# A change to a kernel

A Trainium2 kernel in Tile for eight cores. Each change is traced through the code before it is run; then its result is given, and at the end why.

## The inputs

From the reference program:

~~~python
kernel_name = 'mk_xattn_seq_d1_seqx_r8_5d478d'
_drawn_inputs = setup_float32
def setup_float32(seed: int=0):
    np.random.seed(seed)
    _w = jnp.asarray
    def _rec_inputs():
        import jax
        import jax.numpy as jnp
        _rk = jax.random.key(0)
        x = -0.0002928 + 1 * jax.random.normal(jax.random.fold_in(_rk, 1), (1, 1024, 128), jnp.float32)
        _lenS = 1024 - jax.random.randint(jax.random.fold_in(_rk, 7), (1,), 0, max(1, 1024 // 4) + 1, jnp.int32)
        _lenS2 = 6404 - jax.random.randint(jax.random.fold_in(_rk, 8), (1,), 0, max(1, 6404 // 4) + 1, jnp.int32)
        _ctx_1024P = jax.random.normal(jax.random.fold_in(_rk, 11), (1, 16, 128), jnp.float32)
        _ctx_1024c = jax.random.dirichlet(jax.random.fold_in(_rk, 511), 0.3 * jnp.ones((16,), jnp.float32), (1, 6404))
        _ctx_1024t = jnp.einsum('bsk,bkd->bsd', _ctx_1024c, _ctx_1024P)
        _ctx_1024t = _ctx_1024t * jax.lax.rsqrt(jnp.mean(jnp.square(_ctx_1024t)) + 1e-12) * 0.953939
        ctx_1024 = -1.39393e-06 + 0.999914 * (_ctx_1024t + 0.3 * jax.random.normal(jax.random.fold_in(_rk, 611), (1, 6404, 128), jnp.float32))
        return (x, ctx_1024)
    x, ctx_1024 = _rec_inputs()
    def _L0_xattn_setup():
        import jax, jax.numpy as jnp
        import numpy as np
        N_HEADS, D_MODEL, D_K, D_V = (16, 128, 64, 64)
        B, S = (2, 256)
        key = jax.random.key(0)
        k = jax.random.split(key, 7)
        s = 1.0 / np.sqrt(D_MODEL)
        return {'input_Q': jax.random.normal(k[0], (B, S, D_MODEL), jnp.float32), 'input_K': jax.random.normal(k[1], (B, S, D_MODEL), jnp.float32), 'input_V': jax.random.normal(k[2], (B, S, D_MODEL), jnp.float32), 'W_Q': jax.random.normal(k[3], (D_MODEL, N_HEADS * D_K), jnp.float32) * s, 'W_K': jax.random.normal(k[4], (D_MODEL, N_HEADS * D_K), jnp.float32) * s, 'W_V': jax.random.normal(k[5], (D_MODEL, N_HEADS * D_V), jnp.float32) * s, 'W_O': jax.random.normal(k[6], (N_HEADS * D_V, D_MODEL), jnp.float32) * s}
    _L0_xattn_all = _L0_xattn_setup()
    _L0_xattn_in = {k: v for k, v in _L0_xattn_all.items() if k in ('W_Q', 'W_K', 'W_V', 'W_O')}
    del _L0_xattn_all
    return {'x': x, 'ctx_1024': ctx_1024, 'L0_xattn_W_Q': _L0_xattn_in['W_Q'], 'L0_xattn_W_K': _L0_xattn_in['W_K'], 'L0_xattn_W_V': _L0_xattn_in['W_V'], 'L0_xattn_W_O': _L0_xattn_in['W_O']}
def setup_float32(seed=0):
    import zlib
    import numpy as np
    out = dict(_drawn_inputs(seed))
    spreads = {}
    factors = {}
    for name, (base, spread) in spreads.items():
        noise = np.random.default_rng([zlib.crc32(name.encode()), seed]).standard_normal(out[name].shape)
        drawn = base * np.exp(spread * noise) if base else spread * noise
        out[name] = jnp.asarray(drawn.astype(out[name].dtype))
    for name, factor in factors.items():
        out[name] = (out[name] * factor).astype(out[name].dtype)
    return out
def setup_inputs():
    return {k: jnp.asarray(v).astype(jnp.bfloat16) for k, v in setup_float32(0).items()}
~~~

## The kernel

This version passes the check below.

~~~python
import contextlib
import concourse.bass as bass
import concourse.tile as tile
from concourse import mybir
from concourse.masks import make_identity
BF = mybir.dt.bfloat16
F32 = mybir.dt.float32
I32 = mybir.dt.int32
AF = mybir.ActivationFunctionType
ALU = mybir.AluOpType
ET = mybir.EngineType
NQ, D, NK = 1024, 128, 6404
NT = 50
NREM = NK - NT * 128
NJ = 8
CORES = [list(range(8))]
CHUNKS = [4] * 12 + [2]
STARTS = [sum(CHUNKS[:i]) for i in range(len(CHUNKS))]
QBS = [256, 256, 256, 128, 128]
NB = len(QBS)
L0 = 10
FLAG_B = 2
SAFE_SCORE = 64.0
BOUND_LIMIT = (8.0 * SAFE_SCORE) ** 2
SPLIT_A, SPLIT_B = [42, 43, 44, 45], [46, 47, 48, 49]
QOFF = [sum(QBS[:i]) for i in range(NB)]
def input_shard_spec():
    ax = ("core_a", "core_b", "hbm")
    return {
        "L0_xattn_W_Q": (None, ax),
        "L0_xattn_W_K": (None, ax),
        "L0_xattn_W_V": (None, ax),
    }
def where(t):
    for i in range(len(CHUNKS) - 1, -1, -1):
        if t >= STARTS[i]:
            return i, t - STARTS[i]
def group_len(b):
    return 2 if b == 0 else 768 // QBS[b]
def places(b, n):
    w = QBS[b]
    if n * w < 768:
        return [[(h, a * w) for h in range(2)] for a in range(n)]
    m = 512 // w
    return [[(h, a * w) if a < m else (2, (h * (n - m) + a - m) * w) for h in range(2)] for a in range(n)]
def groups_of(b):
    n = group_len(b)
    if b == 3:
        return [list(range(g, g + 6)) for g in range(0, 42, 6)] + [list(range(42, 46)), list(range(46, 50))]
    if b == NB - 1:
        return [list(range(g, g + 6)) for g in range(0, 42, 6)] + [SPLIT_A, SPLIT_B]
    return [list(range(g, min(g + n, NT))) for g in range(0, NT, n)]
def units(b, ts):
    if ts is SPLIT_A:
        u = []
        for a in range(4):
            u += [(ts[a], 0, 0, a * 128), (ts[a], 1, 1, a * 128)]
        return u + [(t, 0, 2, a * 128) for a, t in enumerate(SPLIT_B)]
    if ts is SPLIT_B:
        return [(t, 1, 0, a * 128) for a, t in enumerate(ts)]
    return [(t, h, *pl[h]) for t, pl in zip(ts, places(b, len(ts))) for h in range(2)]
def kernel(tc: tile.TileContext, ins: dict, outs: list) -> None:
    nc = tc.nc
    x_d = ins["x"][0]
    c_d = ins["ctx_1024"][0]
    out_d = outs[0][0]
    x_v = x_d.rearrange("(j p) d -> p j d", j=NJ)
    o_v = out_d.rearrange("(j p) d -> p j d", j=NJ)
    with contextlib.ExitStack() as es:
        cp = es.enter_context(tc.sbuf_pool(name="const", bufs=1))
        wp = es.enter_context(tc.sbuf_pool(name="work", bufs=14))
        ep = es.enter_context(tc.sbuf_pool(name="ep", bufs=2))
        pa = es.enter_context(tc.psum_pool(name="pacc", bufs=1))
        first_es, rest_es = contextlib.ExitStack(), contextlib.ExitStack()
        pm0 = first_es.enter_context(tc.psum_pool(name="pm0", bufs=1))
        pp0 = first_es.enter_context(tc.psum_pool(name="ps0", bufs=2))
        pools = {}
        es.enter_context(tc.manual_schedule(engines={ET.PE, ET.Activation, ET.DVE, ET.SP}))
        ident = cp.tile([128, 128], BF, name="ident")
        wq = cp.tile([128, 128], BF, name="wq")
        wk = cp.tile([128, 128], BF, name="wk")
        wv = cp.tile([128, 128], BF, name="wv")
        wo = cp.tile([128, 8, 128], BF, name="wo")
        x_sb = cp.tile([128, NJ, 128], BF, name="x_sb")
        xT0 = cp.tile([128, 256], BF, name="xT0")
        xT1 = cp.tile([128, 768], BF, name="xT1")
        qT0 = cp.tile([128, 256], BF, name="qT0")
        qT1 = cp.tile([128, 768], BF, name="qT1")
        ctail = cp.tile([128, NREM], BF, name="ctail")
        cT_t = [cp.tile([128, n, 128], BF, name=f"cT{i}") for i, n in enumerate(CHUNKS)]
        kT_t = [cp.tile([128, n, 128], BF, name=f"kT{i}") for i, n in enumerate(CHUNKS)]
        v_t = [cp.tile([128, n, 2, 65], BF, name=f"v{i}") for i, n in enumerate(CHUNKS)]
        warm = cp.tile([128, 1], F32, name="warm")
        wsrc = cp.tile([128, 512], BF, name="wsrc")
        zk = cp.tile([128, 184], BF, name="zk")
        crep = cp.tile([128, 32, NREM], BF, name="crep")
        vrep = cp.tile([64, 2, 65], BF, name="vrep")
        vmask = cp.tile([64, 16], BF, name="vmask")
        vl = cp.tile([64, 8, 2, 65], BF, name="vl")
        pls = [cp.tile([64, 128], BF, name=f"pl{i}") for i in range(2)]
        wid = [QBS[b] + (2 if b == FLAG_B else 0) for b in range(NB)]
        rbuf = [cp.tile([128, 8, wid[b]], BF, name=f"rbuf{b}") for b in range(NB)]
        sbuf = [cp.tile([128, wid[b]], BF, name=f"sbuf{b}") for b in range(NB)]
        sbuf4b = cp.tile([128, 128], BF, name="sbuf4b")
        wo1 = cp.tile([128, 128], BF, name="wo1")
        woc = cp.tile([128, 8, 128], BF, name="woc")
        xc = cp.tile([128, 2, 128], BF, name="xc")
        eps = cp.tile([128, 1], F32, name="eps")
        qz = cp.tile([128, 2, 768], BF, name="qz")
        bo = cp.tile([128, 128], BF, name="bo")
        ones = cp.tile([128, 128], BF, name="ones")
        ksum = cp.tile([128, len(CHUNKS) * 128 + 8], BF, name="ksum")
        qsq = cp.tile([128, 1024], BF, name="qsq")
        mxs = cp.tile([128, 6], F32, name="mxs")
        bnd = cp.tile([128, 2], F32, name="bnd")
        bad = cp.tile([128, 1], I32, name="bad")
        def q_ap(b):
            return qT0[:] if b == 0 else qT1[:, QOFF[b] - 256:QOFF[b] - 256 + QBS[b]]
        nc.gpsimd.dma_start(out=wk[:], in_=ins["L0_xattn_W_K"][:, :])
        make_identity(nc, ident[:])
        nc.scalar.dma_start(out=wq[:], in_=ins["L0_xattn_W_Q"][:, :])
        nc.scalar.dma_start(out=wv[:], in_=ins["L0_xattn_W_V"][:, :])
        nc.vector.memset(wsrc[:, 0:128], 0.0)
        nc.vector.memset(warm[:], 1.0)
        nc.vector.memset(wsrc[:, 128:512], 0.0)
        for i, n in enumerate(CHUNKS):
            nc.vector.memset(v_t[i][:, :, :, 64:65], 1.0)
        nc.scalar.preload_act_table_set("natural_log_exp_and_others")
        nc.scalar.activation(warm[:], warm[:], AF.Exp)
        hp0 = pa.tile([128, 512], F32, tag="acc1", name="hp0")
        def heat(n, cols=512, hp=None):
            hp = hp0 if hp is None else hp
            for _ in range(n):
                nc.tensor.matmul(hp[:, 0:cols], wsrc[:, 0:128], wsrc[:, 0:cols], start=True, stop=True)
        heat(19, 128)
        def load_c(i):
            n, s = CHUNKS[i], STARTS[i]
            cf = cT_t[i][:].rearrange("p t k -> p (t k)")
            nc.sync.dma_start_transpose(out=cf, in_=c_d[s * 128:(s + n) * 128, :])
        nc.sync.dma_start(out=x_sb[:, 0:2, :], in_=x_v[:, 0:2, :])
        for i in range(len(CHUNKS)):
            load_c(i)
            if i == 2:
                nc.sync.dma_start(out=x_sb[:, 2:4, :], in_=x_v[:, 2:4, :])
            if i == 8:
                nc.sync.dma_start(out=x_sb[:, 4:8, :], in_=x_v[:, 4:8, :])
        nc.sync.dma_start(out=wo[:], in_=ins["L0_xattn_W_O"].rearrange("(r p) d -> p r d", p=128))
        pid = nc.sync.partition_id()
        nc.sync.dma_start(out=wo1[:], in_=ins["L0_xattn_W_O"][bass.ds(pid * 128, 128), :])
        nc.gpsimd.memset(zk[:], 0.0)
        nc.gpsimd.memset(ones[:], 1.0)
        nc.gpsimd.memset(eps[:], 1e-5)
        nc.gpsimd.memset(qz[:], 0.0)
        nc.gpsimd.dma_start(out=ctail[:], in_=c_d[NK - NREM:NK, :].rearrange("k d -> d k"))
        nc.gpsimd.memset(bo[:], 0.0)
        nc.gpsimd.memset(bo[0:64, 0:64], 1.0)
        nc.gpsimd.memset(bo[64:128, 64:128], 1.0)
        nc.gpsimd.memset(vrep[:, :, 64:65], 1.0)
        nc.gpsimd.memset(vmask[:], 1.0)
        nc.gpsimd.affine_select(out=vmask[:], in_=vmask[:], pattern=[[-4, 16]], base=0,
                                channel_multiplier=1, compare_op=ALU.is_ge, fill=0.0)
        nc.gpsimd.affine_select(out=vmask[:], in_=vmask[:], pattern=[[4, 16]], base=3,
                                channel_multiplier=-1, compare_op=ALU.is_ge, fill=0.0)
        nc.gpsimd.tensor_copy(crep[:], ctail[:].unsqueeze(1).to_broadcast([128, 32, NREM]))
        def scratch(tag, dt=F32):
            return pm0.tile([128, 512], dt, tag=tag, name="scratch" + tag)
        def spare(tag, dt=F32):
            return pa.tile([128, 512], dt, tag=tag, name="spare" + tag)
        def score_tile(b):
            if b == 0:
                return pp0.tile([128, 2, 512], F32, tag="s", name="sp0")
            return pools["s"].tile([128, 3, 512], F32, tag="s", name="sp")
        def misc(b, name, dt=F32):
            return pa.tile([128, 512], dt, tag=f"acc{b % 2}", name=name)
        def x_rest(tile, lo):
            xp = tile
            for k in range(2):
                nc.tensor.transpose(xp[:, k * 128:(k + 1) * 128], x_sb[:, 2 + lo // 128 + k, :], ident[:])
            nc.vector.tensor_copy(xT1[:, lo:lo + 256], xp[:, 0:256])
        def q_rest(t, lo, hi):
            nc.tensor.matmul(t[:, 0:hi - lo], wq[:], xT1[:, lo:hi], start=True, stop=True)
            nc.vector.tensor_copy(qT1[:, lo:hi], t[:, 0:hi - lo])
            nc.gpsimd.tensor_copy(qz[0:64, 0, lo:hi], qT1[0:64, lo:hi])
            nc.gpsimd.tensor_copy(qz[64:128, 1, lo:hi], qT1[64:128, lo:hi])
        def k_part(sp, i, lo=0, hi=None, eng="dve"):
            hi = CHUNKS[i] if hi is None else hi
            kp = sp[:, 0:(hi - lo) * 128]
            nc.tensor.matmul(kp, wk[:], cT_t[i][:, lo:hi, :].rearrange("p t k -> p (t k)"), start=True, stop=True)
            kd = kT_t[i][:, lo:hi, :].rearrange("p t k -> p (t k)")
            if eng == "act":
                nc.scalar.copy(kd, kp)
            else:
                nc.vector.tensor_copy(kd, kp)
        def v_part(sp, i, lo=0, hi=None, eng="dve"):
            hi = CHUNKS[i] if hi is None else hi
            vp = sp[:, 0:(hi - lo) * 128].rearrange("p (t h d) -> p t h d", h=2, d=64)
            for t in range(lo, hi):
                nc.tensor.matmul(vp[:, t - lo], cT_t[i][:, t, :], wv[:], start=True, stop=True)
            if eng == "act":
                nc.scalar.copy(v_t[i][:, lo:hi, :, 0:64], vp)
            else:
                nc.vector.tensor_copy(v_t[i][:, lo:hi, :, 0:64], vp)
        def k_norms(i, e):
            n = CHUNKS[i]
            kf = kT_t[i][:].rearrange("p t k -> p (t k)")
            sq = ep.tile([128, 512], BF, tag="sq" if e is nc.vector else "sqp", name="sq")
            e.tensor_tensor(sq[:, 0:n * 128], kf, kf, ALU.mult)
            if n > 2:
                e.tensor_tensor(sq[:, 0:256], sq[:, 0:256], sq[:, 256:512], ALU.add)
            e.tensor_tensor(ksum[:, i * 128:(i + 1) * 128], sq[:, 0:128], sq[:, 128:256], ALU.add)
        def rest_norms():
            o = len(CHUNKS) * 128
            nc.gpsimd.tensor_tensor(ksum[:, o:o + 8], zk[:, 56:64], zk[:, 56:64], ALU.mult)
            nc.gpsimd.tensor_tensor(qsq[:, 0:256], qT0[:], qT0[:], ALU.mult)
            nc.gpsimd.tensor_tensor(qsq[:, 256:1024], qT1[:], qT1[:], ALU.mult)
        def norm_max(k):
            if k < 4:
                src = ksum[:, k * 418:(k + 1) * 418]
            else:
                src = qsq[:, (k - 4) * 512:(k - 3) * 512]
            w = src.shape[1]
            t = misc(2, "nrm")
            nc.tensor.matmul(t[:, 0:w], bo[:], src, start=True, stop=True)
            nc.vector.reduce_max(mxs[:, k:k + 1], t[:, 0:w], axis=mybir.AxisListType.X)
        def bound_flag():
            nc.vector.reduce_max(bnd[:, 0:1], mxs[:, 0:4], axis=mybir.AxisListType.X)
            nc.vector.reduce_max(bnd[:, 1:2], mxs[:, 4:6], axis=mybir.AxisListType.X)
            nc.vector.tensor_tensor(bnd[:, 0:1], bnd[:, 0:1], bnd[:, 1:2], ALU.mult)
            nc.vector.tensor_scalar(sbuf[FLAG_B][:, 256:257], bnd[:, 0:1], BOUND_LIMIT, None, ALU.is_le)
            nc.vector.tensor_scalar(sbuf[FLAG_B][:, 257:258], bnd[:, 0:1], BOUND_LIMIT, None, ALU.is_le)
        def all_flags():
            t = misc(3, "flg")
            nc.tensor.matmul(t[:, 0:8], ones[:], rbuf[FLAG_B][:, :, 256], start=True, stop=True)
            nc.vector.reduce_sum(bnd[:, 1:2], t[:, 0:8], axis=mybir.AxisListType.X)
            nc.vector.tensor_scalar(bad[:], bnd[:, 1:2], 1023.5, None, ALU.is_lt)
        def rem_a():
            t = spare("acc0")
            tk, tv = t[:, 128:128 + NREM], t[:, 0:128]
            nc.tensor.matmul(tk, wk[:], ctail[:], start=True, stop=True)
            nc.tensor.matmul(tv, crep[:].rearrange("p c k -> p (c k)"), wv[:], start=True, stop=True)
            nc.vector.tensor_copy(zk[0:64, 56:60], tk[0:64, :])
            nc.vector.tensor_copy(zk[64:128, 60:64], tk[64:128, :])
            nc.vector.tensor_copy(vrep[:, :, 0:64], tv[0:64, :].rearrange("p (h d) -> p h d", h=2))
            nc.gpsimd.tensor_tensor(vl[:], vrep[:].unsqueeze(1).to_broadcast([64, 8, 2, 65]),
                                    vmask[:].rearrange("p (j h) -> p j h", h=2).unsqueeze(3).to_broadcast([64, 8, 2, 65]),
                                    ALU.mult)
        def rem_b(k, step=0):
            if step == 0:
                rb["t"] = (spare("acc1") if k == 0 else misc(1, "rb"))[:, 0:128]
            t = rb["t"]
            last = 1 if k == 0 else NJ - 1
            for j in (2 * step + 2 * k, 2 * step + 2 * k + 1):
                q = qT0[:, j * 128:(j + 1) * 128] if j < 2 else qT1[:, (j - 2) * 128:(j - 1) * 128]
                nc.tensor.matmul(t, zk[:, 56 - 8 * j:184 - 8 * j], q, start=(j == 2 * k), stop=(j == last))
            if j == last:
                nc.scalar.activation(pls[k][:], t[0:64, :], AF.Exp, scale=0.125)
        rb = {}
        def qk(b, ts):
            n, w = len(ts), QBS[b]
            if b and "s" not in pools:
                first_es.close()
                pools["s"] = rest_es.enter_context(tc.psum_pool(name="ps", bufs=2, reuse_waits="tile"))
            sp = score_tile(b)
            q = q_ap(b)
            if ts is SPLIT_A or ts is SPLIT_B:
                for t, h, k, c in units(b, ts):
                    i, o = where(t)
                    nc.tensor.matmul(sp[:, k, c:c + w], kT_t[i][h * 64:(h + 1) * 64, o, :],
                                     q[h * 64:(h + 1) * 64, :], start=True, stop=True)
                p = wp.tile([128, 3, 512], BF, tag="p", name="p")
                nb = 3 if ts is SPLIT_A else 1
                nc.scalar.activation(p[:, 0:nb, :], sp[:, 0:nb, :], AF.Exp, scale=0.125)
                return p
            pl_ = places(b, n)
            for a, t in enumerate(ts):
                i, o = where(t)
                if pl_[a][0][0] == 2:
                    c, d = pl_[a][0][1], pl_[a][1][1]
                    r = sp[:, 2, :].rearrange("p (h x) -> p h x", h=2)
                    nc.tensor.matmul(r[:, :, c:c + w], kT_t[i][:, o, :],
                                     qz[:, :, QOFF[b] - 256:QOFF[b] - 256 + w], start=True, stop=True)
                    continue
                for h in range(2):
                    k, c = pl_[a][h]
                    nc.tensor.matmul(sp[:, k, c:c + w],
                                     kT_t[i][h * 64:(h + 1) * 64, o, :],
                                     q[h * 64:(h + 1) * 64, :],
                                     start=True, stop=True)
            p = wp.tile([128, 3, 512], BF, tag="p", name="p")
            if n * w < 768:
                nc.scalar.activation(p[:, 0:2, 0:n * w], sp[:, 0:2, 0:n * w], AF.Exp, scale=0.125)
            else:
                nc.scalar.activation(p[:], sp[:], AF.Exp, scale=0.125)
            return p
        def av(b, acc, ts, p):
            w = QBS[b]
            nq = w // 128
            pl_ = places(b, len(ts))
            for a, t in enumerate(ts):
                i, o = where(t)
                for h in range(2):
                    k, c = pl_[a][h]
                    for qt in range(nq):
                        r = h * nq + qt
                        for half in range(len(acc)):
                            rows = slice(half * 64, half * 64 + 64) if len(acc) == 2 else slice(0, 128)
                            nc.tensor.matmul(acc[half][:, r, :],
                                             p[rows, k, c + qt * 128:c + (qt + 1) * 128],
                                             v_t[i][rows, o, h, :],
                                             start=(t == 0 and r == 0), stop=(half == 1 and t == NT - 1),
                                             skip_group_check=True)
        def av_head(h, acc, ts, p):
            b = NB - 1
            for t, hh, k, c in units(b, ts):
                if hh != h:
                    continue
                i, o = where(t)
                nc.tensor.matmul(acc[:], p[:, k, c:c + 128], v_t[i][:, o, h, :],
                                 start=(t == 0), stop=(t == NT - 1), skip_group_check=True)
                if t == 0:
                    nc.tensor.matmul(acc[:], pls[1][:], vl[:, QOFF[b] // 128, h, :],
                                     start=False, stop=False, skip_group_check=True)
        def av_rem(b, acc):
            nq = QBS[b] // 128
            for h in range(2):
                for qt in range(nq):
                    j = QOFF[b] // 128 + qt
                    nc.tensor.matmul(acc[0][:, h * nq + qt, :], pls[min(b, 1)][:], vl[:, j, h, :],
                                     start=False, stop=True, skip_group_check=True)
        st8 = [dict() for _ in range(NB)]
        def fin_a(b, acc):
            nq = QBS[b] // 128
            if len(acc) == 2:
                a0 = ep.tile([128, 2 * nq, 65], F32, tag="a0", name="a0")
                nc.vector.tensor_copy(a0[:], acc[0][:])
                tot = ep.tile([128, 2 * nq, 65], F32, tag="tot", name="tot")
                nc.vector.tensor_tensor(tot[:], a0[:], acc[1][:], ALU.add)
            else:
                tot = acc[0]
            cx = ep.tile([128, nq, 2, 64], BF, tag="cx", name="cx")
            rl = ep.tile([128, 2 * nq, 1], F32, tag="rl", name="rl")
            nc.vector.reciprocal(rl[:], tot[:, :, 64:65])
            nc.vector.tensor_tensor(cx[:].rearrange("p q h d -> p h q d"),
                                    tot[:, :, 0:64].rearrange("p (h q) d -> p h q d", h=2),
                                    rl[:].rearrange("p (h q) o -> p h q o", h=2).to_broadcast([128, 2, nq, 64]),
                                    ALU.mult)
            st8[b]["cx"] = cx
        cx4 = cp.tile([128, 2, 64], BF, name="cx4")
        def fin_head(h, acc):
            rl = ep.tile([128, 1], F32, tag="rl4", name="rl4")
            nc.vector.reciprocal(rl[:], acc[:, 64:65])
            nc.vector.tensor_tensor(cx4[:, h, :], acc[:, 0:64], rl[:].to_broadcast([128, 64]), ALU.mult)
        def send_head(h):
            b, rows = NB - 1, slice(h * 64, h * 64 + 64)
            tp = pa.tile([128, 128], BF, tag=f"acc{1 - h}", name="cxt4")
            if h == 0:
                nc.tensor.transpose(tp[0:64, :], cx4[:, 0, :], ident[:])
            else:
                nc.tensor.transpose(tp[:], cx4[:].rearrange("p h d -> p (h d)"), ident[:])
            src = sbuf[b] if h == 0 else sbuf4b
            nc.vector.tensor_copy(src[rows, :], tp[rows, :])
            cc = coll["cc"]
            inc = cc.remote_dma_broadcast_einops(rbuf[b][rows], src[rows], remote_sem=cc.sems[b + h],
                                                 repeat="R p f -> S p R f", local_sem=cc.sems[NB + 1])
            cc.wait_inc(cc.sems[b + h], inc, acquire=[rbuf[b][rows]])
            if h == 1:
                cc.wait_inc(cc.sems[NB + 1], 2 * nc.gpsimd.remote_dma_broadcast_local_sem_inc,
                            acquire_for_writing=[sbuf[b][0:64], sbuf4b[64:128]], block_collective=True)
        coll = {}
        ces = contextlib.ExitStack()
        def fin_b(b):
            nq = QBS[b] // 128
            cx = st8[b]["cx"]
            tp = pa.tile([128, nq, 128], BF, tag=f"acc{(b + 1) % 2}", name="cxt")
            for q in range(nq):
                nc.tensor.transpose(tp[:, q, :], cx[:, q].rearrange("p h d -> p (h d)"), ident[:])
            if b >= 3:
                nc.vector.tensor_copy(sbuf[b][:], tp[:].rearrange("p q d -> p (q d)"))
                send(b)
            else:
                cxT = ep.tile([128, nq, 128], BF, tag="cxT", name="cxT")
                nc.vector.tensor_copy(cxT[:], tp[:])
                st8[b]["cxT"] = cxT
        def fin_c(b):
            cxT = st8[b]["cxT"]
            op = misc(b + 1, "op")
            for q in range(2):
                nc.tensor.matmul(op[:, q * 128:(q + 1) * 128], cxT[:, q, :], wo1[:], start=True, stop=True)
            nc.vector.tensor_copy(sbuf[b][:, 0:256], op[:, 0:256])
            send(b)
        def send(b):
            if b == 0:
                nc.gpsimd.tensor_copy(rbuf[0][:, 0, 0:QBS[0]], sbuf[0][:, 0:QBS[0]])
                coll["cc"] = ces.enter_context(
                    tc.collective(replica_groups=CORES, shared_outs=[r[:] for r in rbuf], sems=NB + 2))
            cc = coll["cc"]
            inc = cc.remote_dma_broadcast_einops(rbuf[b][:], sbuf[b][:], remote_sem=cc.sems[b],
                                                 repeat="R p f -> S p R f")
            cc.wait_inc(cc.sems[b], inc, acquire=[rbuf[b][:]])
        def project(yp, rb, w, q, start=True):
            for r in range(8):
                nc.tensor.matmul(yp, rb[:, r, q * 128:(q + 1) * 128], w[:, r, :],
                                 start=(start and r == 0), stop=(r == 7))
        def center(dst, src, n):
            ms = ep.tile([128, n, 1], F32, tag="ms", name="ms")
            nc.vector.reduce_sum(ms[:, :, 0], src, axis=mybir.AxisListType.X)
            nc.vector.scalar_tensor_tensor(dst, ms[:].to_broadcast([128, n, 128]), -1.0 / 128, src,
                                           ALU.mult, ALU.add)
        def ln_x(b, yp):
            nc.tensor.matmul(yp, ident[:], xc[:, b - 3, :], start=True, stop=False)
        def ln_tail(b, yp):
            project(yp, rbuf[b], woc, 0, start=False)
            ss = ep.tile([128, 1], F32, tag="ss", name="ss")
            jk = ep.tile([128, 128], BF, tag="jk", name="jk")
            nc.scalar.activation(jk[:], yp, AF.Square, accum_out=ss[:])
            y = ep.tile([128, 1], F32, tag="yt", name="yt")
            nc.scalar.activation(y[:], ss[:], AF.Ln, scale=1.0 / 128, bias=eps[:])
            nc.scalar.activation(y[:], y[:], AF.Exp, scale=-0.5)
            o = ep.tile([128, 128], BF, tag="ot", name="ot")
            nc.scalar.activation(o[:], yp, AF.Copy, scale=y[:])
            nc.sync.dma_start(out=o_v[:, QOFF[b] // 128, :], in_=o[:])
        sums = {}
        def ln_sum(b):
            sums[b] = ep.tile([128, 2, 128], F32, tag="yps", name="yps")
            nc.vector.reduce_sum(sums[b][:].rearrange("p q d -> p (q d)"),
                                 rbuf[b][:, :, 0:256].rearrange("p r f -> p f r"), axis=mybir.AxisListType.X)
        def ln_rest(b):
            layernorm_of(sums[b], None, slice(QOFF[b] // 128, QOFF[b] // 128 + 2), 2)
        def layernorm(b):
            ln_sum(b)
            ln_rest(b)
        def layernorm_of(yp, ypp, js, nq):
            if yp is None:
                yp = ep.tile([128, nq, 128], F32, tag="yps", name="yps")
            yf = yp[:].rearrange("p q d -> p (q d)")
            if ypp is None:
                ypp = yf
            nc.vector.tensor_tensor(yf, ypp[:, 0:nq * 128],
                                    x_sb[:, js, :].rearrange("p j d -> p (j d)"), ALU.add)
            st = ep.tile([128, nq, 6], F32, tag="st", name="st")
            mv = ep.tile([128, nq, 2], F32, tag="mv", name="mv")
            for q in range(nq):
                nc.vector.bn_stats(st[:, q, :], yp[:, q, :])
            for q in range(nq):
                nc.vector.bn_aggr(mv[:, q, :], st[:, q, :])
            v = ep.tile([128, nq], F32, tag="v", name="v")
            nc.vector.tensor_scalar(v[:], mv[:, :, 1], 1e-5, None, ALU.add)
            y = ep.tile([128, nq], F32, tag="y", name="y")
            nc.vector.tensor_scalar(y[:].bitcast(I32), v[:].bitcast(I32), 1, None, ALU.arith_shift_right)
            nc.vector.tensor_scalar(y[:].bitcast(I32), y[:].bitcast(I32), -1.0, float(0x5f3759df),
                                    ALU.mult, ALU.add)
            t = ep.tile([128, nq], F32, tag="t", name="t")
            for _ in range(2):
                nc.vector.tensor_tensor(t[:], y[:], y[:], ALU.mult)
                nc.vector.scalar_tensor_tensor(t[:], t[:], -0.5, v[:], ALU.mult, ALU.mult)
                nc.vector.scalar_tensor_tensor(y[:], t[:], 1.5, y[:], ALU.add, ALU.mult)
            o = ep.tile([128, nq, 128], BF, tag="o", name="o")
            for q in range(nq):
                nc.vector.tensor_scalar(o[:, q, :], yp[:, q, :], mv[:, q, 0:1], y[:, q:q + 1],
                                        ALU.subtract, ALU.mult)
            nc.sync.dma_start(out=o_v[:, js, :], in_=o[:])
        def slow_path():
            ssend = cp.tile([128, NJ * 128], BF, name="ssend")
            srecv = cp.tile([128, 8, NJ * 128], BF, name="srecv")
            nch = len(CHUNKS)
            qall = cp.tile([128, 2, NQ], BF, name="qall")
            cxall = cp.tile([128, 2, NJ, 64], BF, name="cxall")
            vh = cp.tile([128, NT, 65], BF, name="vh")
            vhr = cp.tile([64, 65], BF, name="vhr")
            kr = cp.tile([128, NREM], BF, name="kr")
            nc.vector.memset(qall[:], 0.0)
            for h in range(2):
                hr = slice(h * 64, h * 64 + 64)
                nc.vector.tensor_copy(qall[hr, h, 0:256], qT0[hr, :])
                nc.vector.tensor_copy(qall[hr, h, 256:1024], qT1[hr, :])
            with tc.For_i(0, 2, 1) as h:
                for c in range(nch):
                    s0 = STARTS[c]
                    nc.vector.tensor_copy(vh[:, s0:s0 + CHUNKS[c], :].unsqueeze(2), v_t[c][:, :, bass.ds(h, 1), :])
                nc.vector.tensor_copy(vhr[:].unsqueeze(1), vrep[:, bass.ds(h, 1), :])
                nc.vector.tensor_copy(kr[:], zk[:, bass.ds(h * 4 + 56, NREM)])
                with tc.For_i(0, NJ, 1) as j:
                    qs = ep.tile([128, 128], BF, tag="qs", name="qs")
                    nc.vector.tensor_copy(qs[:].unsqueeze(1), qall[:, bass.ds(h, 1), bass.ds(j * 128, 128)])
                    def score(c):
                        sp = pools["s"].tile([128, 512], F32, tag="s", name="ssp")
                        if c < nch:
                            w = CHUNKS[c] * 128
                            k = kT_t[c][:].rearrange("p t k -> p (t k)")
                        else:
                            w, k = NREM, kr[:]
                        nc.tensor.matmul(sp[:, 0:w], qs[:], k, start=True, stop=True)
                        return sp, w
                    mx = ep.tile([128, nch + 1], F32, tag="smx", name="smx")
                    for c in range(nch + 1):
                        sp, w = score(c)
                        nc.vector.reduce_max(mx[:, c:c + 1], sp[:, 0:w], axis=mybir.AxisListType.X)
                    nb = ep.tile([128, 1], F32, tag="snb", name="snb")
                    nc.vector.reduce_max(nb[:], mx[:], axis=mybir.AxisListType.X)
                    nc.vector.tensor_scalar(nb[:], nb[:], -0.125, None, ALU.mult)
                    acc = pa.tile([128, 65], F32, tag="acc0", name="sacc")
                    for c in range(nch + 1):
                        sp, w = score(c)
                        p = wp.tile([128, 512], BF, tag="p", name="sp_p")
                        nc.scalar.activation(p[:, 0:w], sp[:, 0:w], AF.Exp, bias=nb[:], scale=0.125)
                        tp = pa.tile([128, 4, 128], BF, tag="acc1", name="stp")
                        pT = wp.tile([128, 4, 128], BF, tag="spT", name="spT")
                        if c < nch:
                            n = CHUNKS[c]
                            for t in range(n):
                                nc.tensor.transpose(tp[:, t, :], p[:, t * 128:(t + 1) * 128], ident[:])
                            nc.vector.tensor_copy(pT[:, 0:n, :], tp[:, 0:n, :])
                            for t in range(n):
                                nc.tensor.matmul(acc[:], pT[:, t, :], vh[:, STARTS[c] + t, :],
                                                 start=(c == 0 and t == 0), stop=False)
                        else:
                            nc.tensor.transpose(tp[0:NREM, 0, :], p[:, 0:NREM], ident[:])
                            nc.vector.tensor_copy(pT[0:NREM, 0, :], tp[0:NREM, 0, :])
                            nc.tensor.matmul(acc[:], pT[0:NREM, 0, :], vhr[0:NREM, :], start=False, stop=True)
                    rl = ep.tile([128, 1], F32, tag="srl", name="srl")
                    nc.vector.reciprocal(rl[:], acc[:, 64:65])
                    nc.vector.tensor_scalar(cxall[:, bass.ds(h, 1), bass.ds(j, 1), :],
                                            acc[:, 0:64].unsqueeze(1).unsqueeze(1), rl[:], None, ALU.mult)
            with tc.For_i(0, NJ, 1) as j:
                cx = ep.tile([128, 2, 1, 64], BF, tag="scx", name="scx")
                nc.vector.tensor_copy(cx[:], cxall[:, :, bass.ds(j, 1), :])
                tp = pa.tile([128, 128], BF, tag="acc1", name="scxt")
                nc.tensor.transpose(tp[:], cx[:].rearrange("p h o d -> p (h o d)"), ident[:])
                nc.vector.tensor_copy(ssend[:, bass.ds(j * 128, 128)], tp[:])
            with tc.collective(replica_groups=CORES, shared_outs=[srecv[:]], sems=1) as cc:
                (recv,) = cc.sems
                inc = cc.remote_dma_broadcast_einops(srecv[:], ssend[:], remote_sem=recv,
                                                     repeat="R p f -> S p R f")
                cc.wait_inc(recv, inc, acquire=[srecv[:]])
            with tc.For_i(0, NJ, 1) as j:
                rj = ep.tile([128, 8, 128], BF, tag="rj", name="rj")
                nc.vector.tensor_copy(rj[:], srecv[:, :, bass.ds(j * 128, 128)])
                yp = pa.tile([128, 128], F32, tag="acc0", name="syp")
                project(yp[:], rj, wo, 0)
                layernorm_of(None, yp, bass.ds(j, 1), 1)
        AV_STEP = {m: 0 for m in range(L0)}
        AV_STEP.update({25: 2, 26: 2, 27: 2, 28: 2, 29: 2, 46: 2, 62: 2, 70: 2})
        budget = 0
        LN_AT = {1: (0, 9), 2: (1, 12)}
        seq = [(b, ts) for b in range(NB) for ts in groups_of(b)]
        ps, accs = {}, {}
        qp0 = pa.tile([128, 512], F32, tag="acc0", name="qp0")
        st = score_tile(0)
        xp0 = scratch("k", BF)
        for j in range(2):
            nc.tensor.transpose(xp0[:, j * 128:(j + 1) * 128], x_sb[:, j, :], ident[:])
        nc.vector.tensor_copy(xT0[:], xp0[:, 0:256])
        heat(5, 128, hp0)
        sv = scratch("v")
        nc.tensor.matmul(qp0[:, 0:128], wq[:], xT0[:, 0:128], start=True, stop=True)
        nc.tensor.matmul(sv[:, 0:128], wq[:], xT0[:, 128:256], start=True, stop=True)
        nc.vector.tensor_copy(qT0[:, 0:128], qp0[:, 0:128])
        nc.scalar.copy(qT0[:, 128:256], sv[:, 0:128])
        k_part(st[:, 0, :], 0, 0, 1, eng="act")
        k_part(scratch("k"), 0, 1, 2)
        k_part(scratch("v"), 0, 2, 4)
        gi = [0] * NB
        later = []
        n_av = 0
        def step_av(n):
            b, ts = seq[n]
            first, last = ts[0] == 0, ts[-1] == NT - 1
            if b == NB - 1:
                g = gi[b]
                gi[b] += 1
                if first:
                    accs[b] = [pa.tile([128, 65], F32, tag="acc1", name="acc1"), None]
                if ts is not SPLIT_B:
                    av_head(0, accs[b][0], ts, ps[n])
                later.append((ts, ps.pop(n)))
                if ts is SPLIT_A:
                    fin_head(0, accs[b][0])
                if g == 1:
                    fin_b(b - 1)
                if g == 2:
                    ln_rest(2)
                if g >= 2 and accs[b][1] is None:
                    accs[b][1] = pa.tile([128, 65], F32, tag="acc0", name="acc0")
                for _ in range(2 if g < 6 else len(later)):
                    if g >= 2 and later:
                        av_head(1, accs[b][1], *later.pop(0))
                if last:
                    assert not later
                    fin_head(1, accs[b][1])
                return
            if first:
                nq = QBS[b] // 128
                tags = ("acc0", "acc1") if b == 0 else (f"acc{(b + 1) % 2}",)
                accs[b] = [pa.tile([128, 2 * nq, 65], F32, tag=g, name=g) for g in tags]
            av(b, accs[b], ts, ps.pop(n))
            if last and b == 0:
                av_rem(b, accs[b])
            if b:
                after_av(b, gi[b])
            if last:
                fin_a(b, accs[b])
            gi[b] += 1
        def after_av(b, gi):
                if gi == 2:
                    fin_b(b - 1)
                if gi == (13 if b == 1 else 1):
                    av_rem(b, accs[b])
                if b == 1 and gi in (5, 7):
                    x_rest(misc(1, "xp", BF), 128 * (gi - 3))
                if b == 1 and gi in (6, 8):
                    q_rest(misc(1, "qp"), 128 * (gi - 4), 128 * (gi - 2))
                if b == 1 and gi == 9:
                    rest_norms()
                if b == 1 and gi in (9, 10, 11):
                    rem_b(1, gi - 9)
                if b == 1 and 3 <= gi < 16:
                    k_norms(gi - 3, nc.vector if gi % 2 else nc.gpsimd)
                if b == 2 and 5 <= gi < 11:
                    norm_max(gi - 5)
                if b == 2 and gi == 11:
                    bound_flag()
                if b < 4 and gi == 3:
                    fin_c(b - 1)
                if b in LN_AT and gi == LN_AT[b][1]:
                    layernorm(LN_AT[b][0])
                if b == 3 and gi == 6:
                    ln_sum(2)
                if b == 3 and gi == 7:
                    all_flags()
                if b == 1 and gi == 11:
                    center(woc[:], wo[:], 8)
                if b == 3 and gi == 3:
                    center(xc[:], x_sb[:, 6:8, :], 2)
        for m, (b, ts) in enumerate(seq):
            ps[m] = qk(b, ts)
            budget += AV_STEP.get(m, 1)
            while n_av < budget:
                step_av(n_av)
                n_av += 1
            if b == 0:
                if m == 0:
                    k_part(scratch("k"), 1)
                if m == 1:
                    v_part(scratch("v"), 0)
                elif m and m % 2 == 0 and m < 24:
                    if m // 2 + 1 < len(CHUNKS):
                        k_part(scratch("k"), m // 2 + 1)
                    v_part(scratch("v"), m // 2)
                if m == 23:
                    v_part(scratch("k"), 12)
                if m in (1, 2, 3):
                    heat((4, 2, 2)[m - 1], 128, hp0)
                if m == 3:
                    x_rest(spare("acc1", BF), 0)
                if m == 5:
                    q_rest(spare("acc1"), 0, 256)
                if m == 5:
                    rem_a()
                if m == 7:
                    rem_b(0)
        while n_av < len(seq):
            step_av(n_av)
            n_av += 1
        tailt = score_tile(1)
        yps = score_tile(1)
        y3, y4 = yps[:, 0, 0:128], tailt[:, 1, 0:128]
        hp = tailt[:, 0, :]
        ln_x(3, y3)
        ln_x(4, y4)
        send_head(0)
        heat(2, 128, hp)
        send_head(1)
        heat(4, 128, hp)
        ln_tail(3, y3)
        heat(9, 128, hp)
        ln_tail(4, y4)
        ces.close()
        flag = nc.values_load(bad[0:1, 0:1], min_val=0, max_val=1)
        with tc.If(flag != 0):
            slow_path()
        rest_es.close()
~~~

## The check

Each version is built for the chip and then run in the instruction-level simulator with its race detector on. The run must end, and the outputs must be finite and agree with the reference within bounds. A version can fail by a data race, a semaphore race, a deadlock, NaN or inf, wrong values, a read of memory that it has not written, or a refusal by the build. The simulator fills memory that was never written with NaN and refuses most reads of bytes that still belong to an earlier tile. Tile gives a tile its slot at its first write; tiles of one tag take their slots in the order in which the code first writes them, while other ready work may be reordered; a deadlock over slots is found when the kernel is built. The race detector takes semaphore waits and drains, with what follows from them, as order. Queue order serves between TensorE's matmuls and transposes, except in the row-tile case below; on another engine it does not order a compute instruction's write after an earlier compute instruction's read, whatever the distance. It also counts as data races, when nothing orders them, two engines on one PSUM bank and 32-partition quadrant, reads included; two matmuls from different row tiles of one tiling mode into one bank and quadrant; and two Pool instructions in which different Q7 cores both read or both write the same 16 partitions, the cores being counted from each operand's start partition. A wait on an engine's compute instruction covers its earlier compute instructions. Most reads of SBUF or PSUM bytes last written under another tensor's name are refused, padding included.

## Change 1, to the kernel above

~~~diff
--- before.py
+++ after.py
@@ -99,8 +99,10 @@
         vl = cp.tile([64, 8, 2, 65], BF, name="vl")
         pls = [cp.tile([64, 128], BF, name=f"pl{i}") for i in range(2)]
         wid = [QBS[b] + (2 if b == FLAG_B else 0) for b in range(NB)]
-        rbuf = [cp.tile([128, 8, wid[b]], BF, name=f"rbuf{b}") for b in range(NB)]
+        rbuf = [cp.tile([128, 8, wid[b]], BF, name=f"rbuf{b}") for b in range(NB - 1)]
         sbuf = [cp.tile([128, wid[b]], BF, name=f"sbuf{b}") for b in range(NB)]
+        rb4 = [cp.tile([128, 4, 128], BF, name=f"rb4{h}") for h in range(2)]
+        woh = [cp.tile([128, 4, 128], BF, name=f"woh{h}") for h in range(2)]
         sbuf4b = cp.tile([128, 128], BF, name="sbuf4b")
         wo1 = cp.tile([128, 128], BF, name="wo1")
         woc = cp.tile([128, 8, 128], BF, name="woc")
@@ -145,6 +147,9 @@
             if i == 8:
                 nc.sync.dma_start(out=x_sb[:, 4:8, :], in_=x_v[:, 4:8, :])
         nc.sync.dma_start(out=wo[:], in_=ins["L0_xattn_W_O"].rearrange("(r p) d -> p r d", p=128))
+        for h in range(2):
+            nc.sync.dma_start(out=woh[h][:].rearrange("(r p) a d -> r p (a d)", p=16),
+                              in_=ins["L0_xattn_W_O"].rearrange("(r h p a) d -> h r p (a d)", h=2, p=16, a=4)[h])
         pid = nc.sync.partition_id()
         nc.sync.dma_start(out=wo1[:], in_=ins["L0_xattn_W_O"][bass.ds(pid * 128, 128), :])
         nc.gpsimd.memset(zk[:], 0.0)
@@ -360,9 +365,10 @@
             src = sbuf[b] if h == 0 else sbuf4b
             nc.vector.tensor_copy(src[rows, :], tp[rows, :])
             cc = coll["cc"]
-            inc = cc.remote_dma_broadcast_einops(rbuf[b][rows], src[rows], remote_sem=cc.sems[b + h],
-                                                 repeat="R p f -> S p R f", local_sem=cc.sems[NB + 1])
-            cc.wait_inc(cc.sems[b + h], inc, acquire=[rbuf[b][rows]])
+            inc = cc.remote_dma_broadcast_einops(rb4[h][:], src[rows], remote_sem=cc.sems[b + h],
+                                                 repeat="R (p a) f -> S (R p) a f", sizes={"a": 4},
+                                                 local_sem=cc.sems[NB + 1])
+            cc.wait_inc(cc.sems[b + h], inc, acquire=[rb4[h][:]])
             if h == 1:
                 cc.wait_inc(cc.sems[NB + 1], 2 * nc.gpsimd.remote_dma_broadcast_local_sem_inc,
                             acquire_for_writing=[sbuf[b][0:64], sbuf4b[64:128]], block_collective=True)
@@ -392,15 +398,19 @@
             if b == 0:
                 nc.gpsimd.tensor_copy(rbuf[0][:, 0, 0:QBS[0]], sbuf[0][:, 0:QBS[0]])
                 coll["cc"] = ces.enter_context(
-                    tc.collective(replica_groups=CORES, shared_outs=[r[:] for r in rbuf], sems=NB + 2))
+                    tc.collective(replica_groups=CORES, shared_outs=[r[:] for r in rbuf + rb4], sems=NB + 2))
             cc = coll["cc"]
             inc = cc.remote_dma_broadcast_einops(rbuf[b][:], sbuf[b][:], remote_sem=cc.sems[b],
                                                  repeat="R p f -> S p R f")
             cc.wait_inc(cc.sems[b], inc, acquire=[rbuf[b][:]])
-        def project(yp, rb, w, q, start=True):
-            for r in range(8):
+        def project(yp, rb, w, q, start=True, lo=0, hi=8):
+            for r in range(lo, hi):
                 nc.tensor.matmul(yp, rb[:, r, q * 128:(q + 1) * 128], w[:, r, :],
                                  start=(start and r == 0), stop=(r == 7))
+        def project_heads(yp):
+            for h in range(2):
+                for a in range(4):
+                    nc.tensor.matmul(yp, rb4[h][:, a, :], woh[h][:, a, :], start=False, stop=(h == 1 and a == 3))
         def center(dst, src, n):
             ms = ep.tile([128, n, 1], F32, tag="ms", name="ms")
             nc.vector.reduce_sum(ms[:, :, 0], src, axis=mybir.AxisListType.X)
@@ -409,7 +419,6 @@
         def ln_x(b, yp):
             nc.tensor.matmul(yp, ident[:], xc[:, b - 3, :], start=True, stop=False)
         def ln_tail(b, yp):
-            project(yp, rbuf[b], woc, 0, start=False)
             ss = ep.tile([128, 1], F32, tag="ss", name="ss")
             jk = ep.tile([128, 128], BF, tag="jk", name="jk")
             nc.scalar.activation(jk[:], yp, AF.Square, accum_out=ss[:])
@@ -623,6 +632,8 @@
                     fin_c(b - 1)
                 if b in LN_AT and gi == LN_AT[b][1]:
                     layernorm(LN_AT[b][0])
+                if b == 2 and gi in (2, 3):
+                    center(woh[gi - 2][:], woh[gi - 2][:], 4)
                 if b == 3 and gi == 6:
                     ln_sum(2)
                 if b == 3 and gi == 7:
@@ -666,13 +677,14 @@
         y3, y4 = yps[:, 0, 0:128], tailt[:, 1, 0:128]
         hp = tailt[:, 0, :]
         ln_x(3, y3)
+        project(y3, rbuf[3], woc, 0, start=False, hi=4)
+        send_head(0)
+        project(y3, rbuf[3], woc, 0, start=False, lo=4)
+        ln_tail(3, y3)
+        send_head(1)
         ln_x(4, y4)
-        send_head(0)
-        heat(2, 128, hp)
-        send_head(1)
-        heat(4, 128, hp)
-        ln_tail(3, y3)
-        heat(9, 128, hp)
+        heat(14, 128, hp)
+        project_heads(y4)
         ln_tail(4, y4)
         ces.close()
         flag = nc.values_load(bad[0:1, 0:1], min_val=0, max_val=1)
~~~

### Trace

1. Hunks in order.
 - (a) `rbuf` loses index 4; `rb4[h]` and `woh[h]`, each [128, 4, 128] BF, are added.
 - (b) Two SP loads fill `woh[h]` from W_O.
 - (c) `send_head` broadcasts into `rb4[h]` with "R (p a) f -> S (R p) a f", a=4, on the same `cc.sems[b + h]`.
 - (d) `shared_outs` becomes `rbuf + rb4`; `project` gains `lo`, `hi`; `project_heads` is new.
 - (e) `ln_tail` drops its `project`.
 - (f) `center` runs in place on `woh` at b == 2, gi 2 and 3.
 - (g) The tail is reordered over `y3`, `y4`, `hp`, and the tags acc0 and acc1.

2. Hunk (a). Is any `rbuf[4]` still used? `send(b)` runs for b = 0 to 3: 0, 1, 2 from `fin_c` and 3 from `fin_b`. `project` reads `rbuf[3]`, `layernorm` reads 0 and 1, `ln_sum(2)` reads 2, and `all_flags` reads `rbuf[FLAG_B]`. `send_head` now uses `rb4`. No index 4 remains. Space per partition: minus 2048 bytes for `rbuf4`, plus 2 x 1024 for `rb4`, plus 2 x 1024 for `woh`, so 2048 more. The growth is small.

3. Hunk (b), values. The source view "(r h p a) d -> h r p (a d)" at [h] gives W_O row r*128 + h*64 + 4p + a. The destination is partition r*16 + p, slot a. For r=0, p=0, h=1: rows 64 to 67 go to partition 0. Middle, r=3, p=5, h=0: rows 404 to 407 go to partition 53. Last, r=7, p=15, h=1: rows 1020 to 1023 go to partition 127. All 128 partitions are filled with 512 elements each, and both sides have shape [8, 16, 512].

4. Hunk (b), legality. The destination view "(r p) a d -> r p (a d)" has partitions in two dims: r steps 16 rows, p steps one. The Trainium skill's DMA page warns that a non-leading SBUF dim stepping whole partitions mis-addresses, because the partition is taken from dim 0 only. Is this such a pattern when lowered? Here r = 8 with step 16 rows and p = 16 with step 1 row form exactly one run of 128 partitions, unlike the page's "(k p) f -> p k f", which transposes. The pair collapses into a single leading dim [row, 128] with 512 contiguous elements behind it, and the DRAM side is eight runs of 8192 elements. Whether the builder collapses it is not printed. Sent uncollapsed, the page would put p inside partition 16r and leave the other partitions unwritten. This is a real residual risk, not a demonstrated failure.

5. Hunk (c), values. The source is `src[rows]`, 64 partitions by 128, split as p=16, a=4. Core R's dv row 4p+a of head h lands at `rb4[h][R*16+p, a, :]`. For R=3, p=5, a=2: row 22 goes to partition 53, slot 2. `woh[0][53, 2]` holds W_O row 3*128 + 22 = 406, which is core 3's head 0, dv 22. The pairing is right. For h=1, `sbuf4b[64:128]` row 64+22 meets row 3*128+64+22. The eight cores fill partitions 0-15 through 112-127, so no two senders overlap.

6. Legality of (c). On the source, a steps one partition inside p, which again splits partitions. The call takes `sizes={"a": 4}`, so a split axis is part of its interface. How it cuts the transfer, for instance one DMA per a or per partition, is not shown, and no guess is taken.

7. Semaphores. The count is `NB + 2` = 7: 0 to 3 for `send`, 4 and 5 for the heads, 6 local. Bytes sent per head are unchanged, and the increment waited for is the returned `inc`. The local wait stays `2 * nc.gpsimd.remote_dma_broadcast_local_sem_inc` over two sends. `acquire=[rb4[h][:]]` covers exactly what `project_heads` reads, and both tiles are in `shared_outs`. No local engine writes `rb4`, and the reads in `project_heads` wait for the arrival through `acquire`, so nothing local races with the arriving bytes.

8. Hunk (d), flags. `project(y3, ..., hi=4)` issues r = 0 to 3, all with start False and stop False. `lo=4` issues r = 4 to 7, with stop at r == 7. `ln_x(3, y3)` opened the group with start=True. `project_heads` issues eight matmuls on `y4` with start=False, stop on h=1, a=3, after `ln_x(4, y4)`. Each lhsT is [128, 128] and rhs [128, 128], legal for TensorE with output in one bank.

9. Does something clear the bits of an open group? Between the halves of y3 stands `send_head(0)`'s transpose into tag acc1, another bank. `y4` is bank 1 of `tailt` and `hp` is bank 0 of the same tile. `heat(14)` with start=True clears bank 0 only, as the PSUM page confines the clear to the bank holding the output. `y3` is bank 0 of `yps`, a different tile. No clear reaches either sum.

10. Slots. In tag "s", bufs=2, `yps` is first written by `ln_x(3)` and `tailt` by `ln_x(4)`, the same order as before. They replace the score tiles of the last two groups, whose exps have already been consumed by `step_av`. In `send_head(0)` acc1 held `accs[4][0]`, last read by `fin_head(0)`; in `send_head(1)` acc0 held `accs[4][1]`, last read by `fin_head(1)`. Both readers are earlier on DVE, so neither slot waits for ever.

11. Deadlock across cores? TensorE now waits for `rbuf[3]` before the transposes of `send_head(0)`. `send(3)` is issued on every core at g == 1 of b == 4, before this point, and needs nothing from `send_head`. Each core's block 3 therefore goes out regardless of its peers' tails. `project_heads` comes after both sends on every core. No cycle forms.

12. `ln_tail(3)` is now issued before `send_head(1)`. It holds ACT instructions and an SP store, while `send_head(1)` uses TensorE, DVE and Pool, so no queue inversion arises. ACT reads `yps` bank 0 while TensorE writes `tailt` and acc0: different banks. Tags ss, jk, yt and ot have two buffers for two calls.

13. Hunk (f). `center(woh[gi - 2][:], woh[gi - 2][:], 4)` reduces into `ms`, then writes `woh` elementwise over its own input with identical APs, each element read before its own write. Slots gi=2 and gi=3 exist for b == 2 (17 groups), and `woh` was loaded by SP far earlier; Tile's tracking orders the load, both DVE steps and the later matmuls. The shapes [128, 4, 128] and [128, 4, 1] match. `xc` is centred too, so y4 has zero mean as `ln_tail` requires. The slow path keeps uncentred `wo`.

14. Weighing. Values, groups, banks, slots, semaphores and queue order all close. The riskiest new access is the `woh` load through "(r p) a d -> r p (a d)". Its r and p form a single contiguous run of 128 partitions, as that rearrange line shows, and this supports it without fully settling its lowering. The split inside the broadcast is second. If either were mis-addressed, the first symptom would be `center` or `project_heads` reading unwritten bytes. The forecast is a pass with that reservation.

Verdict before the run: it passes the check (chance of passing: 62 in 100).

### Result

The version read memory that it had not written, or went out of bounds.

~~~text
concourse.bass_interp.WorkerFailure: Worker process crashed during simulation: 1 (exit code 1), 2 (exit code 1), 3 (exit code 1), 4 (exit code 1), 5 (exit code 1), 6 (exit code 1), 7 (exit code 1), 8 (exit code 1)
Worker 1 raised ValueError: woh0_184: access pattern [[8192, 8], [1, 8192]] at element offset 0, with 2-byte elements, spans bytes [0, 16384) of each partition, counted from the tensor's first byte there, but the tensor's bytes there are [0, 1024). On trn2 a run past the end does not wrap into the next partition: it lands on whatever is allocated after the tensor in the same one. Keep the access inside the tensor, or allocate one tensor that covers the whole range
(The other workers' errors are in this exception's `raised`, and on stderr.)
~~~

## Trying a fix

Step 4 named this risk. In woh0_184's pattern, [8192, 8] is r, 16 rows of 512 elements, and [1, 8192] is p merged with (a d): 16384 bytes where one partition holds 1024. A repair must keep p leading, with one DMA per h and r.

~~~diff
--- before.py
+++ after.py
@@ -149,6 +149,8 @@
         nc.sync.dma_start(out=wo[:], in_=ins["L0_xattn_W_O"].rearrange("(r p) d -> p r d", p=128))
         for h in range(2):
-            nc.sync.dma_start(out=woh[h][:].rearrange("(r p) a d -> r p (a d)", p=16),
-                              in_=ins["L0_xattn_W_O"].rearrange("(r h p a) d -> h r p (a d)", h=2, p=16, a=4)[h])
+            for r in range(8):
+                lo = r * 128 + h * 64
+                nc.sync.dma_start(out=woh[h][r * 16:(r + 1) * 16, :, :],
+                                  in_=ins["L0_xattn_W_O"][lo:lo + 64, :].rearrange("(p a) d -> p a d", a=4))
         pid = nc.sync.partition_id()
         nc.sync.dma_start(out=wo1[:], in_=ins["L0_xattn_W_O"][bass.ds(pid * 128, 128), :])
~~~

Each load has 16 partitions in dim 0 and 512 elements per partition, so none runs past its 1024 bytes. Slices 16r to 16r+15 fill all 128 partitions with the rows step 3 lists. SP gains 14 DMAs, none transposing. The remaining risk is the broadcast's "R (p a) f" split of the source partitions: the build accepted it, but the workers' crash leaves its bytes untested. A pass is more likely than not. Chance of passing: 66 in 100.

The patched version passed the check.

The run confirms that the sixteen slice loads cure the address fault, and the split "R (p a) f" ran and passed too, though no run tested it alone and the patched version was not run on a chip. No order is added; each `woh` load gives up its single transfer. "must keep p leading, with one DMA per h and r" asks too much: it is enough that dim 0 alone carries the partitions.

## Why change 1 failed

The deciding rule stands in the Trainium skill's DMA page: an SBUF-side pattern takes its partition from dim 0 only, and later steps run on inside that partition's row. Before the change, the SBUF side of each plain load kept its partitions whole in dim 0, as `wo[:]` does. By that page, a pattern whose later dim steps whole partitions, as change 1's `woh` load has, also mis-addresses on a chip (measured on trn2): the data lands in unrelated SBUF bytes, though this kernel was not run there.

The trace in hindsight. Step 4 went wrong in its weighing. It quoted the right rule, then wrote that "The pair collapses into a single leading dim [row, 128]", and granted in the same step that nothing printed shows the builder doing so. It also set aside the page's "(k p) f -> p k f" as different because that one transposes, although the rule covers any non-leading dim that steps whole partitions. Multiplying out the steps from a row of 512 elements would have shown the overrun before the run.

Step 3's claim that all 128 partitions are filled holds for the flat reading only, and so does step 5's statement that `woh[0][53, 2]` holds W_O row 406. Step 14 leaned on step 4: it ranked the right access riskiest but forecast a pass, and it named, as the first symptom, `center` or `project_heads` reading unwritten bytes, while the check refused the access first. The second doubt, the split "R (p a) f" in the broadcast, also stands in the patched version, which passed in the simulator.

To carry over: when a plain DMA's SBUF side is rearranged so that the partition axis splits into two dims, multiply out the steps: only dim 0 may move across partitions, even where the split is in order and looks mergeable.
